# A change to a kernel

A Trainium2 kernel in raw Bass. Each change is traced through the code before it is run; then its result is given, and at the end why.

## The inputs

From the reference program:

~~~python
kernel_name = 'mk_seq_postln_d1_jaxref_r8_3d1109'
~~~

The reference program's inputs, by name, type and shape:

~~~text
L0_attn_x: float32 [4, 256, 256]
L0_attn_w_in: float32 [1280, 256]
L0_attn_w_out: float32 [256, 256]
L0_ffn_gate_w: float32 [64, 256]
L0_ffn_experts_w1: float32 [64, 176, 256]
L0_ffn_experts_w2: float32 [64, 256, 176]
L0_ffn_shared_gate_up: float32 [704, 256]
L0_ffn_shared_down: float32 [256, 352]
~~~

## The kernel

This version passes the check below.

~~~python
from contextlib import ExitStack
import concourse.bass as bass
from concourse import mybir
P = 128
F32 = mybir.dt.float32
BF16 = mybir.dt.bfloat16
U32 = mybir.dt.uint32
I32 = mybir.dt.int32
ALU = mybir.AluOpType
ACT = mybir.ActivationFunctionType
AX_X = mybir.AxisListType.X
B, S, D = 4, 256, 256
T = B * S
TT = T // P
TB = S // P
DC = D // P
HEADS, HD, CHUNK = 16, 16, 64
E, I, K = 64, 176, 6
IH = I // 2
SI = 2 * I
SM = [128, 128, 96]
UNITS = [(n, 0, T // 2) for n in range(3)] + [(n, 2 * S, 3 * S) for n in range(3)] + [(n, 3 * S, T) for n in range(3)]
RMS_EPS, LN_EPS = 1.1920928955078125e-07, 1e-5
W = DC * S
LANE = 2 * HEADS
PMIN, PMAX = 1e-6, 1e6
XC, XV, XI, XW = D, D + E, D + E + 8, D + E + 16
TOP = 2 * E * P
MISS = 8192.0
BIG = 3.0e38
U = 8
UP = U // 2
WP = 12
GROUPS = [1, 1] + [2] * 13 + [1] * 4
IA, IB = P, I - P
ODD = 64
HP = 2 * P + P
G = 4
LAG = 4
C_ID, C_TRI, C_ONE = 0, 128, 256
C_BASE = 384
C_OWN = C_BASE + E
C_IDS = C_OWN + E
C_HS = C_IDS + TT * 8
C_HX = C_HS + DC * LANE
C_TWO, C_EPS, C_RMS = C_HX + 2 * P, C_HX + 2 * P + 1, C_HX + 2 * P + 2
C_END = C_HX + 2 * P + 4
KQ, KK, KV, KA, KG = 0, 1, 2, 3, 4
BK, BV, BA, BG = 1, 2, 3, 4
QIN = (0, 6, 7, 4)
QOUT = (0, 6, 7, 0)
def build(nc, x_tok, x_t, w_in, w_out, gate, w1, w2, gu, down, const, out):
    rows_dram = nc.dram_tensor("slot_rows", [E * P, XW], F32).ap()
    part_dram = nc.dram_tensor("part_rows", [T * K, D], F32).ap()
    with ExitStack() as ctx:
        def sb(name, shape, dt=F32):
            return ctx.enter_context(nc.sbuf_tensor(name, shape, dt))
        def sem(name):
            return ctx.enter_context(nc.semaphore(name))
        bank = [ctx.enter_context(nc.psum_tensor(f"bank{i}", [P, 512], F32)) for i in range(8)]
        cst = sb("cst", [P, C_END])
        xtok = sb("xtok", [P, TT, D])
        xT = sb("xT", [P, B, DC, S])
        win = sb("win", [P, 5, DC, D])
        wout = sb("wout", [P, DC, D])
        gatew = sb("gatew", [P, DC, E])
        guw = sb("guw", [P, DC, 2 * SI])
        downw = sb("downw", [P, 3, D])
        tri = sb("tri", [P, P], BF16)
        ones = sb("ones", [P, P], BF16)
        shared_mem = sb("shared_mem", [P, 18 * W])
        (av0, av1, kk0, kk1, vv0, vv1, gg0, gg1, og0, og1, pref, wk, st, yT) = [
            shared_mem[:, i * W:(i + 1) * W] for i in range(14)]
        qn = [shared_mem[:, (14 + b) * W:(15 + b) * W] for b in range(B)]
        av, kk, vv, gg, og = (av0, av1), (kk0, kk1), (vv0, vv1), (gg0, gg1), (og0, og1)
        sq = (kk1, vv1, gg1, og1)
        xgT, hT, ysb = [shared_mem[:, i * U * D:(i + 1) * U * D].rearrange("p (u d) -> p u d", u=UP if i < 2 else U)
                        for i in range(3)]
        heads = sb("heads", [P, W])
        msq = sb("msq", [P, S])
        rsq = sb("rsq", [P, S])
        res = sb("res", [P, TB, D])
        bst = sb("bst", [P, TB, 6])
        mv = sb("mv", [P, TB, 2])
        rstd = sb("rstd", [P, TB])
        x1 = sb("x1", [P, TT, XW])
        base = sb("base", [P, TT, D])
        x1T = sb("x1T", [P, DC, T])
        top = sb("top", [P, TB, 8])
        ntop = sb("ntop", [P, TB])
        left = sb("left", [P, TB, E])
        lg = sb("lg", [P, TB, E])
        mask = sb("mask", [P, TT, E], BF16)
        ex = sb("ex", [P, TB, E])
        den = sb("den", [P, TB])
        fits = sb("fits", [P, TT, E])
        place_v = sb("place_v", [P, TB, E])
        slot = sb("slot", [P, TT * K], U32)
        sg = [sb(f"sg{i}", [P, 512]) for i in range(2)]
        hsh = sb("hsh", [P, 3, T])
        w1s = sb("w1s", [P, WP - 4, 2 * DC * I])
        w2s = sb("w2s", [P, WP - 4, 3 * D])
        N1, N2 = 2 * DC * I, 3 * D
        inner = hsh[:].rearrange("p n t -> p (n t)")
        spare = [xT[:].rearrange("p b c s -> p (b c s)"), win[:].rearrange("p k c n -> p (k c n)"),
                 inner[:, 0:N1 + N2], inner[:, N1 + N2:2 * (N1 + N2)]]
        w1r = [w1s[:, u, :] for u in range(WP - 4)] + [m[:, 0:N1] for m in spare]
        w2r = [w2s[:, u, :] for u in range(WP - 4)] + [m[:, N1:N1 + N2] for m in spare]
        TD = TT * D
        parts = [xtok[:].rearrange("p t d -> p (t d)"), xT[:].rearrange("p b c s -> p (b c s)"),
                 win[:].rearrange("p k c n -> p (k c n)")[:, 0:TD], hsh[:].rearrange("p n t -> p (n t)")[:, 0:TD],
                 shared_mem[:, 3 * U * D:3 * U * D + TD]]
        parts.append(parts[0])
        xg = sb("xg", [P, U, XW])
        same = sb("same", [P, G, 8])
        found = sb("found", [P, G])
        wts = sb("wts", [P, E])
        rid = sb("rid", [P, E], U32)
        fmv = sb("fmv", [P, TT, 2])
        fstd = sb("fstd", [P, TT])
        fshift = sb("fshift", [P, TT])
        cnt = sb("cnt", [P, E])
        meta = sb("meta", [1, 1], I32)
        over_w = sb("over_w", [P, TT, E])
        over_z = sb("over_z", [P, TT * K], U32)
        over_f = sb("over_f", [P, TT, K])
        ident = cst[:, C_ID:C_ID + P]
        x_loaded = [sem(f"x_loaded{b}") for b in range(B)]
        k_loaded = [sem(f"k_loaded{i}") for i in range(5)]
        loaded = [sem(f"loaded{i}") for i in range(7)]
        LX, LWOUT, LGATE, LGU, LDN, LCST, LDN2 = range(7)
        warm = sem("warm")
        zero_ready = sem("zero_ready")
        rows_zeroed = sem("rows_zeroed")
        tri_ready = sem("tri_ready")
        q_ready = sem("q_ready")
        q_squared = sem("q_squared")
        q_copied = sem("q_copied")
        sumsq_ready = sem("sumsq_ready")
        msq_ready = sem("msq_ready")
        rsq_ready = sem("rsq_ready")
        qscale_ready = sem("qscale_ready")
        qn_ready = sem("qn_ready")
        proj_ready = sem("proj_ready")
        evac = sem("evac")
        kv_ready = sem("kv_ready")
        gated_q_ready = sem("gated_q_ready")
        gated_v_ready = sem("gated_v_ready")
        y_ready = sem("y_ready")
        attn_ready = sem("attn_ready")
        attn_used = sem("attn_used")
        var_ready = sem("var_ready")
        rstd_ready = sem("rstd_ready")
        x1_ready = sem("x1_ready")
        x1t_ready = sem("x1t_ready")
        x1t_copied = sem("x1t_copied")
        logit_ready = sem("logit_ready")
        logit_copied = sem("logit_copied")
        ntop_ready = sem("ntop_ready")
        exp_ready = sem("exp_ready")
        mask_ready = sem("mask_ready")
        rank_ready = sem("rank_ready")
        rank_used = sem("rank_used")
        slot_ready = sem("slot_ready")
        scattered = sem("scattered")
        last_scattered = [sem(f"last_scattered{k}") for k in range(6)]
        sh_gu_ready = sem("sh_gu_ready")
        sh_silu_ready = sem("sh_silu_ready")
        sh_h_ready = sem("sh_h_ready")
        sh_y_ready = sem("sh_y_ready")
        sh_y_used = sem("sh_y_used")
        cnt_ready = sem("cnt_ready")
        meta_ready = sem("meta_ready")
        w_ready = [sem(f"w_ready{u}") for u in range(WP)]
        xg_ready = [sem(f"xg_ready{u}") for u in range(UP)]
        put = [sem(f"put{u}") for u in range(U)]
        found_ready = sem("found_ready")
        xt_ready = sem("xt_ready")
        xt_copied = sem("xt_copied")
        h_ready = sem("h_ready")
        silu_ready = sem("silu_ready")
        ymm_ready = sem("ymm_ready")
        y_copied = sem("y_copied")
        routed_done = sem("routed_done")
        over_zero = sem("over_zero")
        over_zidx = sem("over_zidx")
        over_loaded = sem("over_loaded")
        over_h = sem("over_h")
        over_silu = sem("over_silu")
        over_ymm = sem("over_ymm")
        over_added = sem("over_added")
        over_step = sem("over_step")
        sp_turn = sem("sp_turn")
        parts_loaded = [sem(f"parts_loaded{i}") for i in range(7)]
        parts_used = sem("parts_used")
        fvar_ready = sem("fvar_ready")
        fstd_ready = sem("fstd_ready")
        scale_ready = sem("scale_ready")
        fin_ready = sem("fin_ready")
        fin_last = sem("fin_last")
        out_stored = sem("out_stored")
        dstep = sem("dstep")
        block = ctx.enter_context(nc.Block())
        @block.sync
        def _(sp):
            for kind in (KQ, KA, KK, KV, KG):
                sp.dma_start(win[:, kind], w_in[kind].rearrange("p (c n) -> p c n", c=DC)).then_inc(k_loaded[kind], 16)
                if kind == KQ:
                    sp.dma_start(cst[:], const).then_inc(loaded[LCST], 16)
            sp.dma_start(wout[:], w_out.rearrange("(c p) n -> p c n", p=P)).then_inc(loaded[LWOUT], 16)
            sp.dma_start(xtok[:], x_tok.rearrange("(t p) d -> p t d", p=P)).then_inc(loaded[LX], 16)
            sp.dma_start(gatew[:], gate.rearrange("(c p) n -> p c n", p=P)).then_inc(loaded[LGATE], 16)
            sp.wait_ge(zero_ready, 1)
            sp.dma_start(rows_dram.rearrange("(p n u) w -> p n (u w)", p=P, u=U),
                         xg[:].rearrange("p u w -> p (u w)")[:, None, :].broadcast_to([P, E // U, U * XW])
                         ).then_inc(rows_zeroed, 16)
            sp.dma_start(guw[:], gu.rearrange("(c p) n -> p c n", p=P)).then_inc(loaded[LGU], 16)
            sp.dma_start(downw[:, 0:2, :], down[0:2 * P].rearrange("(c p) n -> p c n", p=P)).then_inc(loaded[LDN], 16)
            sp.dma_start(downw[0:SM[2], 2, :], down[2 * P:SI]).then_inc(loaded[LDN2], 16)
            def load_weights(j):
                sp.dma_start(w1r[j % WP], w1[j * P:(j + 1) * P, :]).then_inc(w_ready[j % WP], 16)
                sp.dma_start(w2r[j % WP], w2[j * P:(j + 1) * P, :]).then_inc(w_ready[j % WP], 16)
            def load_rows(j):
                u = 2 * j % U
                sp.dma_start(xg[:, u:u + 2, :], rows_dram[2 * j * P:2 * (j + 1) * P, :].rearrange("(n p) w -> p n w", p=P)
                             ).then_inc(xg_ready[j % UP], 16)
            for j in range(WP - 2):
                if j == WP - 4:
                    sp.wait_ge(proj_ready, 4 * B)
                load_weights(j)
            sp.wait_ge(scattered, 16 * (TT - TB) * K)
            for j in range(UP):
                if 2 * j < K:
                    for k in range(2 * j, 2 * j + 2):
                        sp.wait_ge(last_scattered[k], 16 * TB)
                load_rows(j)
            for j in range(UP, E // 2):
                sp.wait_ge(xt_ready, j - UP + 1)
                sp.wait_ge(found_ready, (2 * (j - UP) + 1) // G + 1)
                load_rows(j)
                if WP - 2 <= j + 2 < E // 2:
                    if j + 2 < WP:
                        sp.wait_ge(sh_y_used, TT)
                    else:
                        sp.wait_ge(ymm_ready, j + 2 - WP + 1)
                    load_weights(j + 2)
            sp.wait_ge(meta_ready, 1)
            over = sp.value_load(meta[0:1, 0:1], min_val=0, max_val=1)
            with sp.If(over > 0):
                sp.wait_ge(ymm_ready, E // 2)
                with sp.Fori(0, E // 2) as n:
                    sp.dma_start(w1r[0], w1[bass.ds(n * P, P), :]).then_inc(over_loaded, 16)
                    sp.dma_start(w2r[0], w2[bass.ds(n * P, P), :]).then_inc(over_loaded, 16)
                    sp.wait_ge(over_ymm, 2 * TT * n + 2 * TT)
                    sp.sem_inc(sp_turn, 1)
                sp.wait_ge(routed_done, 1)
            rows = part_dram.rearrange("(k p t) d -> k p (t d)", k=K, p=P)
            for k in range(K):
                if k == 0:
                    for e in range(E - K - U + 1, E - K + 1):
                        sp.wait_ge(put[e % U], 16 * (e // U + 1))
                else:
                    sp.wait_ge(put[(E - K + k) % U], 16 * ((E - K + k) // U + 1))
                if k == K - 1:
                    sp.wait_ge(parts_used, 1)
                for h in range(2 if k == K - 1 else 1):
                    n = TD // 2 if k == K - 1 else TD
                    sp.dma_start(parts[k][:, h * n:(h + 1) * n], rows[k][:, h * n:(h + 1) * n]
                                 ).then_inc(parts_loaded[k + h], 16)
            for t in range(TT):
                if t < TT - 1:
                    sp.wait_ge(fin_ready, t + 1)
                else:
                    sp.wait_ge(fin_last, 1)
                sp.dma_start(out[t * P:(t + 1) * P, :], base[:, t, :]).then_inc(out_stored, 16)
            sp.wait_ge(out_stored, 16 * TT)
        @block.gpsimd
        def _(pool):
            nc.gpsimd.memset(xg[:], 0.0).then_inc(zero_ready, 1)
            def gates(b):
                i = b % 2
                pool.wait_ge(evac, 5 * b + 3)
                nc.gpsimd.tensor_tensor(kk[i], kk[i], vv[i], ALU.mult).then_inc(kv_ready, 1)
                pool.wait_ge(evac, 5 * b + 5)
                nc.gpsimd.tensor_tensor(og[i], og[i], vv[i], ALU.mult).then_inc(gated_v_ready, 1)
                pool.wait_ge(qn_ready, b + 1)
                nc.gpsimd.tensor_tensor(gg[i], gg[i], qn[b], ALU.mult).then_inc(gated_q_ready, 1)
            def spread(t, k, done):
                n = t * K + k
                nc.gpsimd.indirect_dma_start(rows_dram, bass.IndirectOffsetOnAxis(ap=slot[:, n:n + 1], axis=0),
                                             x1[:, t, :], None, bounds_check=E * P - 1, oob_is_err=False
                                             ).then_inc(done, 16)
            gates(0)
            gates(1)
            pool.wait_ge(rows_zeroed, 16)
            for t in range(TT - TB):
                pool.wait_ge(slot_ready, t // TB + 1)
                for k in range(K):
                    spread(t, k, scattered)
            pool.wait_ge(slot_ready, B)
            for k in range(K):
                for t in range(TT - TB, TT):
                    spread(t, k, last_scattered[k])
            def put_rows(e):
                pool.wait_ge(found_ready, e // G + 1)
                pool.wait_ge(y_copied, e + 1)
                nc.gpsimd.indirect_dma_start(part_dram, bass.IndirectOffsetOnAxis(ap=rid[:, e:e + 1], axis=0),
                                             ysb[:, e % U, :], None, bounds_check=T * K - 1, oob_is_err=False
                                             ).then_inc(put[e % U], 16)
            for e in range(E):
                put_rows(e)
            for u in range(U):
                pool.wait_ge(put[u], 16 * (E // U))
            pool.wait_ge(meta_ready, 1)
            over = pool.value_load(meta[0:1, 0:1], min_val=0, max_val=1)
            with pool.If(over > 0):
                pool.wait_ge(over_zidx, 5)
                nc.gpsimd.memset(ysb[:, 0, :], 0.0).then_inc(over_zero, 1)
                pool.wait_ge(over_zero, 1)
                for n in range(TT * K):
                    nc.gpsimd.indirect_dma_start(part_dram, bass.IndirectOffsetOnAxis(ap=over_z[:, n:n + 1], axis=0),
                                                 ysb[:, 0, :], None, bounds_check=T * K - 1, oob_is_err=False
                                                 ).then_inc(over_step, 16)
                pool.wait_ge(over_step, 16 * TT * K)
                pool.wait_ge(over_added, E * (TT + 1))
            pool.sem_inc(routed_done, 1)
        @block.scalar
        def _(act):
            for b in range(B):
                act.dma_start(xT[:, b], x_t[b].rearrange("p (c t) -> p c t", c=DC)).then_inc(x_loaded[b], 16)
            act.wait_ge(warm, 1)
            nc.scalar.activation(fstd[:, 0:1], fstd[:, 1:2], ACT.Sqrt)
            for b in range(B):
                act.wait_ge(q_copied, b + 1)
                nc.scalar.activation(sq[b], qn[b], ACT.Square).then_inc(q_squared, 1)
            act.wait_ge(loaded[LCST], 16)
            act.wait_ge(sumsq_ready, B)
            nc.scalar.activation(msq[:], bank[5][:, 0:S], ACT.Sqrt, bias=cst[:, C_RMS:C_RMS + 1]).then_inc(msq_ready, 1)
            def keep_a(b):
                if b >= 2:
                    act.wait_ge(y_ready, b - 1)
                act.wait_ge(proj_ready, 4 * b + 1)
                nc.scalar.activation(av[b % 2][:], bank[BA][:], ACT.Sigmoid, bias=cst[:, C_TWO:C_TWO + 1]).then_inc(evac, 1)
            def keep_k(b):
                act.wait_ge(proj_ready, 4 * b + 2)
                nc.scalar.activation(kk[b % 2][:], bank[BK][:], ACT.Tanh).then_inc(evac, 1)
            def keep_v(b):
                act.wait_ge(proj_ready, 4 * b + 3)
                nc.scalar.activation(vv[b % 2][:], bank[BV][:], ACT.Copy).then_inc(evac, 1)
            def keep_g(b):
                act.wait_ge(proj_ready, 4 * b + 4)
                nc.scalar.activation(gg[b % 2][:], bank[BG][:], ACT.Sigmoid).then_inc(evac, 1)
                nc.scalar.activation(og[b % 2][:], bank[BG][:], ACT.Sigmoid, scale=-1.0).then_inc(evac, 1)
            def root(b):
                act.wait_ge(var_ready, b + 1)
                if b > 0:
                    act.wait_ge(x1_ready, b)
                nc.scalar.activation(rstd[:], mv[:, :, 1], ACT.Sqrt, bias=cst[:, C_EPS:C_EPS + 1]).then_inc(rstd_ready, 1)
            def keep_x1t(b):
                act.wait_ge(x1t_ready, b + 1)
                nc.scalar.activation(x1T[:, :, b * S:(b + 1) * S],
                                     bank[6][:].rearrange("p (c t) -> p c t", c=DC), ACT.Copy).then_inc(x1t_copied, 1)
            def power(b):
                act.wait_ge(ntop_ready, b + 1)
                if b > 0:
                    act.wait_ge(slot_ready, b)
                for i in range(TB):
                    nc.scalar.activation(ex[:, i, :], lg[:, i, :], ACT.Exp,
                                         bias=ntop[:, i:i + 1]).then_inc(exp_ready, 1)
            def shared_gate(n):
                m = SM[n % 3]
                act.wait_ge(sh_gu_ready, 2 * n + 1)
                if n >= 2:
                    act.wait_ge(sh_h_ready, n - 1)
                w = UNITS[n][2] - UNITS[n][1]
                nc.scalar.activation(sg[n % 2][0:m, 0:w], bank[1 + n % 2][0:m, 0:w], ACT.Silu).then_inc(sh_silu_ready, 1)
            keep_a(0)
            keep_k(0)
            keep_v(0)
            keep_g(0)
            keep_a(1)
            keep_k(1)
            root(0)
            keep_v(1)
            keep_g(1)
            keep_x1t(0)
            power(0)
            keep_a(2)
            keep_k(2)
            keep_v(2)
            keep_g(2)
            keep_a(3)
            root(1)
            keep_k(3)
            keep_v(3)
            keep_x1t(1)
            power(1)
            keep_g(3)
            shared_gate(0)
            root(2)
            shared_gate(1)
            keep_x1t(2)
            power(2)
            shared_gate(2)
            shared_gate(3)
            shared_gate(4)
            root(3)
            shared_gate(5)
            keep_x1t(3)
            power(3)
            for n in range(6, 9):
                shared_gate(n)
            def silu(j):
                act.wait_ge(h_ready, j + 1)
                if j >= UP:
                    act.wait_ge(ymm_ready, j - UP + 1)
                nc.scalar.activation(hT[:, j % UP, 0:HP], bank[2 + j % 2][:, 0:HP], ACT.Silu).then_inc(silu_ready, 1)
            def weigh_y(e):
                act.wait_ge(found_ready, e // G + 1)
                if e >= U:
                    act.wait_ge(put[e % U], 16 * (e // U))
                act.wait_ge(ymm_ready, e // 2 + 1)
                nc.scalar.activation(ysb[:, e % U, :], bank[4 + e % 4][:, 0:D], ACT.Copy,
                                     scale=wts[:, e:e + 1]).then_inc(y_copied, 1)
            firsts = [sum(GROUPS[:g]) for g in range(len(GROUPS) + 1)]
            for s in range(1, len(GROUPS) + 2):
                if s <= len(GROUPS):
                    for j in range(firsts[s - 1], firsts[s]):
                        silu(j)
                if s >= 2:
                    for e in range(2 * firsts[s - 2], 2 * firsts[s - 1]):
                        weigh_y(e)
            act.wait_ge(meta_ready, 1)
            over = act.value_load(meta[0:1, 0:1], min_val=0, max_val=1)
            with act.If(over > 0):
                with act.Fori(0, E // 2) as n:
                    for i in range(2):
                        for t in range(TT):
                            act.wait_ge(over_h, 2 * TT * n + i * TT + t + 1)
                            nc.scalar.activation(hT[:, 0, 0:HP], bank[2][:, 0:HP], ACT.Silu).then_inc(over_silu, 1)
            def root_f(g):
                act.wait_ge(fvar_ready, g + 1)
                nc.scalar.activation(fstd[:, g * TB:(g + 1) * TB], fmv[:, g * TB:(g + 1) * TB, 1], ACT.Sqrt,
                                     bias=cst[:, C_EPS:C_EPS + 1]).then_inc(fstd_ready, 1)
            def scale_f(t):
                act.wait_ge(scale_ready, t // TB + 1)
                nc.scalar.activation(base[:, t, :], base[:, t, :], ACT.Identity, bias=fshift[:, t:t + 1],
                                     scale=fstd[:, t:t + 1]).then_inc(fin_ready, 1)
            for g in range(TT // TB):
                root_f(g)
                if g > 0:
                    scale_f(TB * g - 2)
                    scale_f(TB * g - 1)
            scale_f(TT - 2)
        @block.tensor
        def _(pe):
            mm, tp = nc.tensor.matmul, nc.tensor.transpose
            def project(out, kind, b):
                for c2 in range(DC):
                    for c in range(DC):
                        last = mm(out[:, c2 * S:(c2 + 1) * S], win[:, kind, c, c2 * P:(c2 + 1) * P],
                                  xT[:, b, c, :], start=(c == 0), stop=(c == DC - 1))
                return last
            def sum_squares(b):
                pe.wait_ge(q_squared, b + 1)
                for c in range(DC):
                    last = mm(bank[5][b * LANE:(b + 1) * LANE, 0:S],
                              cst[:, C_HS + c * LANE:C_HS + (c + 1) * LANE],
                              sq[b][:, c * S:(c + 1) * S], start=(c == 0), stop=(c == DC - 1))
                last.then_inc(sumsq_ready, 1)
            def spread_scale(b):
                r = slice(b * LANE, (b + 1) * LANE)
                for c in range(DC):
                    last = mm(bank[QOUT[b]][:, c * S:(c + 1) * S], cst[r, C_HX + c * P:C_HX + (c + 1) * P],
                              rsq[r, :], start=True, stop=True)
                last.then_inc(qscale_ready, 1)
            def kind(b, bk, k, done):
                if b == 0:
                    pe.wait_ge(k_loaded[k], 16)
                else:
                    pe.wait_ge(evac, 5 * (b - 1) + done)
                project(bank[bk], k, b).then_inc(proj_ready, 1)
            A_KIND, K_KIND, V_KIND, G_KIND = (BA, KA, 1), (BK, KK, 2), (BV, KV, 3), (BG, KG, 5)
            def attend(b):
                pe.wait_ge(y_ready, b + 1)
                if b == 0:
                    pe.wait_ge(loaded[LWOUT], 16)
                    pe.wait_ge(qn_ready, 3)
                else:
                    pe.wait_ge(attn_used, b)
                for i in range(TB):
                    for c in range(DC):
                        last = mm(bank[7][:, i * D:(i + 1) * D], yT[:, c * S + i * P:c * S + (i + 1) * P],
                                  wout[:, c, :], start=(c == 0), stop=(c == DC - 1))
                last.then_inc(attn_ready, 1)
            def turn_x1(b):
                pe.wait_ge(x1_ready, b + 1)
                if b > 0:
                    pe.wait_ge(x1t_copied, b)
                for i in range(TB):
                    for c in range(DC):
                        last = tp(bank[6][:, c * S + i * P:c * S + (i + 1) * P],
                                  x1[:, b * TB + i, c * P:(c + 1) * P], ident)
                last.then_inc(x1t_ready, 1)
            def logits(b):
                pe.wait_ge(x1t_copied, b + 1)
                if b == 0:
                    pe.wait_ge(loaded[LGATE], 16)
                    pe.wait_ge(msq_ready, 1)
                else:
                    pe.wait_ge(logit_copied, b)
                for i in range(TB):
                    for c in range(DC):
                        last = mm(bank[5][:, i * E:(i + 1) * E], x1T[:, c, b * S + i * P:b * S + (i + 1) * P],
                                  gatew[:, c, :], start=(c == 0), stop=(c == DC - 1))
                last.then_inc(logit_ready, 1)
            def ranks(b):
                pe.wait_ge(mask_ready, b + 1)
                if b == 0:
                    pe.wait_ge(tri_ready, 2)
                else:
                    pe.wait_ge(rank_used, b)
                for i in range(TB):
                    tile = b * TB + i
                    o = bank[0][:, i * E:(i + 1) * E]
                    last = mm(o, tri[:], mask[:, tile, :], start=True, stop=(tile == 0))
                    for k in range(tile):
                        last = mm(o, ones[:], mask[:, k, :], start=False, stop=(k == tile - 1))
                last.then_inc(rank_ready, 1)
            def shared_up(u, part):
                n, t0, t1 = UNITS[u]
                m = SM[n]
                if part == 0:
                    if u == 0:
                        pe.wait_ge(loaded[LGU], 16)
                        pe.wait_ge(evac, 5 * (B - 1) + 2)
                    if u == 1:
                        pe.wait_ge(evac, 5 * B)
                    pe.wait_ge(x1t_copied, t1 // S)
                    if u >= 2:
                        pe.wait_ge(sh_h_ready, u - 1)
                col = part * SI + n * P
                for c in range(DC):
                    last = mm(bank[1 + 2 * part + u % 2][0:m, 0:t1 - t0], guw[:, c, col:col + m], x1T[:, c, t0:t1],
                              start=(c == 0), stop=(c == DC - 1))
                last.then_inc(sh_gu_ready, 1)
            def shared_both(u):
                shared_up(u, 0)
                shared_up(u, 1)
            def shared_down(t):
                if t == 0:
                    pe.wait_ge(loaded[LDN], 16)
                    pe.wait_ge(loaded[LDN2], 16)
                    pe.wait_ge(attn_used, B)
                    pe.wait_ge(x1t_copied, B)
                pe.wait_ge(sh_h_ready, 3 if t < 4 else 6 if t < 6 else 9)
                if t >= 2:
                    pe.wait_ge(sh_y_used, t - 1)
                for n, m in enumerate(SM):
                    last = mm(bank[6 + t % 2][:, 0:D], hsh[0:m, n, t * P:(t + 1) * P], downw[0:m, n, :],
                              start=(n == 0), stop=(n == 2))
                last.then_inc(sh_y_ready, 1)
            pe.wait_ge(k_loaded[KQ], 16)
            for b in range(B):
                pe.wait_ge(x_loaded[b], 16)
                project(bank[QIN[b]], KQ, b).then_inc(q_ready, 1)
            pe.wait_ge(loaded[LCST], 16)
            for b in range(B - 1):
                sum_squares(b)
            kind(0, *A_KIND)
            sum_squares(B - 1)
            kind(0, *K_KIND)
            kind(0, *V_KIND)
            pe.wait_ge(q_copied, B)
            kind(0, *G_KIND)
            pe.wait_ge(rsq_ready, 1)
            for b in range(B - 1):
                spread_scale(b)
            kind(1, *A_KIND)
            kind(1, *K_KIND)
            pe.wait_ge(qn_ready, 1)
            spread_scale(B - 1)
            attend(0)
            kind(1, *V_KIND)
            kind(1, *G_KIND)
            turn_x1(0)
            logits(0)
            kind(2, *A_KIND)
            ranks(0)
            kind(2, *K_KIND)
            kind(2, *V_KIND)
            kind(2, *G_KIND)
            kind(3, *A_KIND)
            attend(1)
            kind(3, *K_KIND)
            kind(3, *V_KIND)
            turn_x1(1)
            logits(1)
            kind(3, *G_KIND)
            ranks(1)
            shared_both(0)
            attend(2)
            shared_both(1)
            turn_x1(2)
            logits(2)
            shared_up(2, 0)
            ranks(2)
            shared_up(2, 1)
            shared_both(3)
            attend(3)
            shared_both(4)
            shared_both(5)
            turn_x1(3)
            logits(3)
            shared_down(0)
            shared_down(1)
            ranks(3)
            for u in range(6, 9):
                shared_both(u)
            for t in range(2, TT):
                shared_down(t)
            pe.wait_ge(rank_used, B)
            for k in range(TT):
                last = mm(bank[5][:, 0:E], ones[:], mask[:, k, :], start=(k == 0), stop=(k == TT - 1))
            last.then_inc(cnt_ready, 1)
            def turn_x(j):
                pe.wait_ge(xg_ready[j % UP], 16 * (j // UP + 1))
                if j >= 2:
                    pe.wait_ge(xt_copied, j - 1)
                for i in range(2):
                    for c in range(DC):
                        last = tp(bank[j % 2][:, i * D + c * P:i * D + (c + 1) * P],
                                  xg[:, (2 * j + i) % U, c * P:(c + 1) * P], ident)
                last.then_inc(xt_ready, 1)
            def up_first(j):
                pe.wait_ge(w_ready[j % WP], 32 * (j // WP + 1))
                if j >= 2:
                    pe.wait_ge(silu_ready, j - 1)
                if j == 0:
                    pe.wait_ge(meta_ready, 1)
                    pe.wait_ge(sh_h_ready, 9)
                pe.wait_ge(xt_copied, j + 1)
                for i in range(2):
                    for c in range(DC):
                        w = (i * DC + c) * I
                        mm(bank[2 + j % 2][:, i * P:(i + 1) * P], w1r[j % WP][:, w:w + IA],
                           xgT[:, j % UP, i * D + c * P:i * D + (c + 1) * P], start=(c == 0), stop=(c == DC - 1))
            def up_rest(j):
                for c in range(DC):
                    for i in range(2):
                        w = (i * DC + c) * I
                        last = mm(bank[2 + j % 2][i * ODD:i * ODD + IB, 2 * P:3 * P], w1r[j % WP][:, w + IA:w + I],
                                  xgT[:, j % UP, i * D + c * P:i * D + (c + 1) * P], start=(c == 0), stop=(c == DC - 1))
                last.then_inc(h_ready, 1)
            def down_first(j):
                pe.wait_ge(silu_ready, j + 1)
                for i in range(2):
                    mm(bank[4 + (2 * j + i) % 4][:, 0:D], hT[:, j % UP, i * P:(i + 1) * P], w2r[j % WP][:, i * D:(i + 1) * D],
                       start=True, stop=False)
            def down_rest(j):
                for i in range(2):
                    r = slice(i * ODD, i * ODD + IB)
                    last = mm(bank[4 + (2 * j + i) % 4][:, 0:D], hT[r, j % UP, 2 * P:3 * P], w2r[j % WP][r, 2 * D:3 * D],
                              start=False, stop=True)
                last.then_inc(ymm_ready, 1)
            firsts = [sum(GROUPS[:g]) for g in range(len(GROUPS) + 1)]
            pairs = [range(firsts[g], firsts[g + 1]) for g in range(len(GROUPS))]
            for s in range(len(GROUPS) + 2):
                if s < len(GROUPS) and s != 1:
                    for j in pairs[s]:
                        turn_x(j)
                if 1 <= s <= len(GROUPS):
                    for j in pairs[s - 1]:
                        up_first(j)
                if s >= 2:
                    if s == 3:
                        pe.wait_ge(sh_y_used, TT)
                    if s >= 4:
                        pe.wait_ge(y_copied, 2 * firsts[s - 1] - 4)
                    for j in pairs[s - 2]:
                        down_first(j)
                if 1 <= s <= len(GROUPS):
                    for j in pairs[s - 1]:
                        up_rest(j)
                if s >= 2:
                    for j in pairs[s - 2]:
                        down_rest(j)
                if s == 1:
                    turn_x(1)
            over = pe.value_load(meta[0:1, 0:1], min_val=0, max_val=1)
            with pe.If(over > 0):
                pe.wait_ge(y_copied, E)
                with pe.Fori(0, E // 2) as n:
                    pe.wait_ge(over_loaded, 32 * n + 32)
                    for i in range(2):
                        r = slice(i * ODD, i * ODD + IB)
                        for t in range(TT):
                            for c in range(DC):
                                mm(bank[2][:, i * P:(i + 1) * P], w1r[0][:, (i * DC + c) * I:(i * DC + c) * I + IA],
                                   x1T[:, c, t * P:(t + 1) * P], start=(c == 0), stop=(c == DC - 1))
                            for c in range(DC):
                                last = mm(bank[2][r, 2 * P:3 * P], w1r[0][:, (i * DC + c) * I + IA:(i * DC + c + 1) * I],
                                          x1T[:, c, t * P:(t + 1) * P], start=(c == 0), stop=(c == DC - 1))
                            last.then_inc(over_h, 1)
                            pe.wait_ge(over_silu, 2 * TT * n + i * TT + t + 1)
                            pe.wait_ge(over_added, 2 * (TT + 1) * n + i * (TT + 1) + t + 1)
                            mm(bank[6][:, 0:D], hT[:, 0, i * P:(i + 1) * P], w2r[0][:, i * D:(i + 1) * D],
                               start=True, stop=False)
                            last = mm(bank[6][:, 0:D], hT[r, 0, 2 * P:3 * P], w2r[0][r, 2 * D:3 * D],
                                      start=False, stop=True)
                            last.then_inc(over_ymm, 1)
        @block.vector
        def _(dve):
            v = nc.vector
            steps = [0]
            def link(ins):
                steps[0] += 1
                ins.then_inc(dstep, 1)
                dve.wait_ge(dstep, steps[0])
            v.memset(fstd[:, 1:2], 1.0).then_inc(warm, 1)
            link(v.memset(heads[:], 0.0))
            link(v.memset(heads[:].rearrange("p (n s) -> p n s", s=CHUNK)[:, :, 0], 1.0))
            link(v.memset(top[:, :, 6:8], BIG))
            for b in range(B):
                dve.wait_ge(q_ready, b + 1)
                v.tensor_copy(qn[b], bank[QIN[b]][:]).then_inc(q_copied, 1)
            dve.wait_ge(loaded[LCST], 16)
            v.tensor_copy(tri[:], cst[:, C_TRI:C_TRI + P]).then_inc(tri_ready, 1)
            v.tensor_copy(ones[:], cst[:, C_ONE:C_ONE + P]).then_inc(tri_ready, 1)
            link(v.tensor_copy(x1[:, :, XI:XI + 8], cst[:, C_IDS:C_IDS + TT * 8].rearrange("p (t k) -> p t k", k=8)))
            def scale_q(b):
                dve.wait_ge(qscale_ready, b + 1)
                v.tensor_tensor(qn[b], qn[b], bank[QOUT[b]][:], ALU.mult).then_inc(qn_ready, 1)
            def prefix(b):
                a = av[b % 2]
                dve.wait_ge(evac, 5 * b + 1)
                link(v.tensor_scalar(a[:], a[:], 0.6, 0.9995, ALU.max, ALU.min))
                link(v.tensor_tensor_scan(pref, heads[:], a[:], 0.0, ALU.max, ALU.mult))
                link(v.memset(a[:, S:S + 1], 0.0))
            def recur(b):
                i = b % 2
                if b < 2:
                    dve.wait_ge(kv_ready, b + 1)
                else:
                    dve.wait_ge(evac, 5 * b + 3)
                    link(v.tensor_tensor(kk[i], kk[i], vv[i], ALU.mult))
                link(v.scalar_tensor_tensor(wk, pref, PMIN, kk[i], ALU.min, ALU.mult))
                link(v.tensor_tensor_scan(st, av[i][:], wk, 0.0, ALU.mult, ALU.add))
            def gate_state(b):
                i = b % 2
                if b < 2:
                    dve.wait_ge(gated_q_ready, b + 1)
                    dve.wait_ge(gated_v_ready, b + 1)
                else:
                    dve.wait_ge(evac, 5 * b + 5)
                    link(v.tensor_tensor(gg[i], gg[i], qn[b], ALU.mult))
                    link(v.tensor_tensor(og[i], og[i], vv[i], ALU.mult))
                link(v.scalar_tensor_tensor(wk, st, PMAX, gg[i], ALU.mult, ALU.mult))
                if b > 0:
                    dve.wait_ge(attn_ready, b)
                v.tensor_tensor(yT, wk, og[i], ALU.add).then_inc(y_ready, 1)
            def moments(b):
                dve.wait_ge(attn_ready, b + 1)
                if b == 0:
                    dve.wait_ge(loaded[LX], 16)
                v.tensor_tensor(res[:], bank[7][:].rearrange("p (t d) -> p t d", t=TB),
                                xtok[:, b * TB:(b + 1) * TB, :], ALU.add).then_inc(attn_used, 1)
                dve.wait_ge(attn_used, b + 1)
                for i in range(TB):
                    link(v.bn_stats(bst[:, i, :], res[:, i, :]))
                for i in range(TB):
                    ins = v.bn_aggr(mv[:, i, :], bst[:, i, :])
                ins.then_inc(var_ready, 1)
            def norm(b):
                dve.wait_ge(rstd_ready, b + 1)
                link(v.reciprocal(rstd[:], rstd[:]))
                for i in range(TB):
                    ins = v.tensor_scalar(x1[:, b * TB + i, 0:D], res[:, i, :], mv[:, i, 0:1], rstd[:, i:i + 1],
                                          ALU.subtract, ALU.mult)
                ins.then_inc(x1_ready, 1)
                dve.wait_ge(x1_ready, b + 1)
            def choose(b):
                dve.wait_ge(logit_ready, b + 1)
                if b > 0:
                    dve.wait_ge(exp_ready, TB * b)
                v.tensor_copy(lg[:], bank[5][:, 0:TB * E].rearrange("p (t e) -> p t e", t=TB)).then_inc(logit_copied, 1)
                dve.wait_ge(logit_copied, b + 1)
                for i in range(TB):
                    link(v.max(left[:, i, 0:8], lg[:, i, :]))
                v.tensor_scalar(ntop[:], left[:, :, 0], -1.0, None, ALU.mult).then_inc(ntop_ready, 1)
                link(v.tensor_copy(top[:, :, 0:6], left[:, :, 0:6]))
                for i in range(TB):
                    link(v.match_replace(left[:, i, :], top[:, i, :], lg[:, i, :], -BIG))
                v.tensor_scalar(mask[:, b * TB:(b + 1) * TB, :], left[:], -0.5 * BIG, None, ALU.is_lt).then_inc(mask_ready, 1)
                dve.wait_ge(mask_ready, b + 1)
            def place(b):
                t0, t1 = b * TB, (b + 1) * TB
                m = mask[:, t0:t1, :]
                dve.wait_ge(exp_ready, TB * (b + 1))
                for i in range(TB):
                    link(v.scalar_tensor_tensor(ex[:, i, :], ex[:, i, :], 1.0, mask[:, t0 + i, :], ALU.mult, ALU.mult,
                                                accum_out=den[:, i:i + 1]))
                link(v.reciprocal(den[:], den[:]))
                for i in range(TB):
                    link(v.tensor_scalar(x1[:, t0 + i, XC:XC + E], ex[:, i, :], den[:, i:i + 1], None, ALU.mult))
                dve.wait_ge(rank_ready, b + 1)
                rank = bank[0][:, 0:TB * E].rearrange("p (t e) -> p t e", t=TB)
                link(v.scalar_tensor_tensor(fits[:, t0:t1, :], rank, P - 0.5, m, ALU.is_lt, ALU.mult))
                v.tensor_tensor(place_v[:], cst[:, None, C_BASE:C_BASE + E].broadcast_to([P, TB, E]), rank,
                                ALU.subtract).then_inc(rank_used, 1)
                dve.wait_ge(rank_used, b + 1)
                link(v.tensor_tensor(place_v[:], place_v[:], fits[:, t0:t1, :], ALU.mult))
                for i in range(TB):
                    link(v.max(x1[:, t0 + i, XV:XV + 8], place_v[:, i, :]))
                v.tensor_scalar(slot[:, t0 * K:t1 * K].rearrange("p (t k) -> p t k", k=K), x1[:, t0:t1, XV:XV + K],
                                -1.0, float(TOP), ALU.mult, ALU.add).then_inc(slot_ready, 1)
            def shared_h(u):
                n, t0, t1 = UNITS[u]
                m = SM[n]
                dve.wait_ge(sh_gu_ready, 2 * u + 2)
                dve.wait_ge(sh_silu_ready, u + 1)
                v.tensor_tensor(hsh[0:m, n, t0:t1], sg[u % 2][0:m, 0:t1 - t0],
                                bank[3 + u % 2][0:m, 0:t1 - t0], ALU.mult).then_inc(sh_h_ready, 1)
            def add_shared(t):
                dve.wait_ge(sh_y_ready, t + 1)
                v.tensor_tensor(base[:, t, :], x1[:, t, 0:D], bank[6 + t % 2][:, 0:D], ALU.add).then_inc(sh_y_used, 1)
            dve.wait_ge(msq_ready, 1)
            v.reciprocal(rsq[:], msq[:]).then_inc(rsq_ready, 1)
            prefix(0)
            recur(0)
            for b in range(B - 1):
                scale_q(b)
            gate_state(0)
            scale_q(B - 1)
            prefix(1)
            moments(0)
            norm(0)
            choose(0)
            place(0)
            recur(1)
            gate_state(1)
            prefix(2)
            moments(1)
            norm(1)
            recur(2)
            choose(1)
            place(1)
            gate_state(2)
            shared_h(0)
            prefix(3)
            moments(2)
            shared_h(1)
            norm(2)
            recur(3)
            choose(2)
            place(2)
            gate_state(3)
            shared_h(2)
            shared_h(3)
            moments(3)
            shared_h(4)
            norm(3)
            shared_h(5)
            choose(3)
            place(3)
            for u in range(6, 9):
                shared_h(u)
            for t in range(TT):
                add_shared(t)
            dve.wait_ge(cnt_ready, 1)
            link(v.tensor_scalar(cnt[:], bank[5][:, 0:E], P + 0.5, None, ALU.is_gt))
            link(v.tensor_reduce(found[:, 0:1], cnt[:], AX_X, ALU.max))
            v.tensor_copy(meta[:], found[0:1, 0:1]).then_inc(meta_ready, 1)
            dve.wait_ge(meta_ready, 1)
            def look(g):
                u = g * G % U
                for j in range(G // 2):
                    dve.wait_ge(xg_ready[u // 2 + j], 16 * (g * G // U + 1))
                own = cst[:, C_OWN + g * G:C_OWN + (g + 1) * G]
                link(v.tensor_tensor(same[:], xg[:, u:u + G, XV:XV + 8], own[:, :, None].broadcast_to([P, G, 8]),
                                     ALU.is_equal))
                link(v.tensor_tensor(same[:], same[:], xg[:, u:u + G, XI:XI + 8], ALU.mult))
                link(v.tensor_reduce(found[:], same[:], AX_X, ALU.add))
                for j in range(G):
                    e = g * G + j
                    v.tensor_copy(wts[:, e:e + 1], xg[:, u + j, XC + e:XC + e + 1])
                v.tensor_scalar(rid[:, g * G:(g + 1) * G], found[:], MISS, None, ALU.add).then_inc(found_ready, 1)
            def keep_x(j):
                if j >= UP:
                    dve.wait_ge(h_ready, j - UP + 1)
                dve.wait_ge(xt_ready, j + 1)
                v.tensor_copy(xgT[:, j % UP, :], bank[j % 2][:, 0:2 * D]).then_inc(xt_copied, 1)
            for j in range(E // 2):
                keep_x(j)
                if 2 * j % G == 0:
                    look(2 * j // G)
            over_n = dve.value_load(meta[0:1, 0:1], min_val=0, max_val=1)
            with dve.If(over_n > 0):
                v.tensor_scalar(over_w[:], fits[:], -1.0, 1.0, ALU.mult, ALU.add).then_inc(over_zidx, 1)
                v.tensor_scalar(over_f[:], x1[:, :, XV:XV + K], 0.5, -MISS, ALU.is_lt, ALU.mult).then_inc(over_zidx, 1)
                dve.wait_ge(over_zidx, 2)
                v.tensor_tensor(over_w[:], over_w[:], x1[:, :, XC:XC + E], ALU.mult).then_inc(over_zidx, 1)
                v.tensor_tensor(over_f[:], over_f[:], x1[:, :, XI:XI + K], ALU.add).then_inc(over_zidx, 1)
                dve.wait_ge(over_zidx, 4)
                v.tensor_scalar(over_z[:].rearrange("p (t k) -> p t k", k=K), over_f[:], 2 * MISS, None,
                                ALU.add).then_inc(over_zidx, 1)
                dve.wait_ge(over_zidx, 5)
                with dve.Fori(0, E // 2) as n:
                    for i in range(2):
                        e = bass.ds(n * 2 + i, 1)
                        v.tensor_copy(found[:, 0:1], over_w[:, 0, e]).then_inc(over_added, 1)
                        for t in range(TT):
                            dve.wait_ge(over_ymm, 2 * TT * n + i * TT + t + 1)
                            v.scalar_tensor_tensor(base[:, t, :], bank[6][:, 0:D], over_w[:, t, e], base[:, t, :],
                                                   ALU.mult, ALU.add).then_inc(over_added, 1)
            flat = base[:].rearrange("p t d -> p (t d)")
            for k in range(K - 1):
                dve.wait_ge(parts_loaded[k], 16)
                v.tensor_tensor(flat, flat, parts[k], ALU.add).then_inc(parts_used, 1)
                dve.wait_ge(parts_used, k + 1)
            def last_add(g):
                dve.wait_ge(parts_loaded[K - 1 + g // 2], 16)
                c = slice(g * TB * D, (g + 1) * TB * D)
                link(v.tensor_tensor(flat[:, c], flat[:, c], parts[K - 1][:, c], ALU.add))
                for i in range(TB):
                    link(v.bn_stats(bst[:, i, :], base[:, g * TB + i, :]))
                for i in range(TB):
                    ins = v.bn_aggr(fmv[:, g * TB + i, :], bst[:, i, :])
                ins.then_inc(fvar_ready, 1)
            def scale(g):
                r = fstd[:, g * TB:(g + 1) * TB]
                dve.wait_ge(fstd_ready, g + 1)
                link(v.reciprocal(r, r))
                v.scalar_tensor_tensor(fshift[:, g * TB:(g + 1) * TB], fmv[:, g * TB:(g + 1) * TB, 0], -1.0, r,
                                       ALU.mult, ALU.mult).then_inc(scale_ready, 1)
            for g in range(TT // TB):
                last_add(g)
                if g > 0:
                    scale(g - 1)
            scale(TT // TB - 1)
            dve.wait_ge(scale_ready, TT // TB)
            t = TT - 1
            v.tensor_scalar(base[:, t, :], base[:, t, :], fmv[:, t, 0:1], fstd[:, t:t + 1],
                            ALU.subtract, ALU.mult).then_inc(fin_last, 1)
def constants():
    import numpy as np
    c = np.zeros((P, C_END), np.float32)
    p = np.arange(P)
    c[:, C_ID:C_ID + P] = np.eye(P)
    c[:, C_TRI:C_TRI + P] = p[:, None] < p[None, :]
    c[:, C_ONE:C_ONE + P] = 1.0
    c[:, C_BASE:C_BASE + E] = TOP - P * np.arange(E)
    c[:, C_OWN:C_OWN + E] = TOP - P * np.arange(E) - p[:, None]
    ids = np.zeros((P, TT, 8))
    ids[:, :, 0:K] = np.arange(K) * T + p[:, None, None] * TT + np.arange(TT)[None, :, None] - MISS
    c[:, C_IDS:C_IDS + TT * 8] = ids.reshape(P, TT * 8)
    c[:, C_TWO] = 2.0
    c[:, C_EPS] = LN_EPS
    c[:, C_RMS] = RMS_EPS
    for n in range(DC):
        head = n * (P // HD) + p // HD
        for half in range(2):
            c[p, C_HS + n * LANE + half * HEADS + head] = 1.0 / HD
        for b in range(B):
            c[b * LANE + head, C_HX + n * P + p] = 1.0
    return c
def kernel(**inputs):
    import numpy as np
    import concourse.bacc as bacc
    from concourse.bass_utils import run_bass_kernel_spmd
    nc = bacc.Bacc("TRN2", target_bir_lowering=False, num_devices=1)
    x = np.ascontiguousarray(inputs["L0_attn_x"]).reshape(T, D)
    w1 = np.asarray(inputs["L0_ffn_experts_w1"])
    w2 = np.asarray(inputs["L0_ffn_experts_w2"])
    turned = w2.transpose(0, 2, 1)
    pairs = np.zeros((E // 2, P, 3, D), np.float32)
    for i in range(2):
        pairs[:, :, i] = turned[i::2, 0:IA]
        pairs[:, i * ODD:i * ODD + IB, 2] = turned[i::2, IA:I]
    pairs = pairs.reshape(E // 2 * P, 3 * D)
    arrays = {
        "x_tok": x,
        "x_t": x.reshape(B, S, DC, P).transpose(0, 3, 2, 1).reshape(B, P, DC * S),
        "w_in": np.asarray(inputs["L0_attn_w_in"]).reshape(5, D, DC, P).transpose(0, 3, 2, 1).reshape(5, P, DC * D),
        "w_out": np.asarray(inputs["L0_attn_w_out"]).T,
        "gate": np.asarray(inputs["L0_ffn_gate_w"]).T,
        "w1": w1.reshape(E // 2, 2, I, DC, P).transpose(0, 4, 1, 3, 2).reshape(E // 2 * P, 2 * DC * I),
        "w2": pairs,
        "gu": np.asarray(inputs["L0_ffn_shared_gate_up"]).T,
        "down": np.asarray(inputs["L0_ffn_shared_down"]).T,
        "const": constants(),
    }
    arrays = {k: np.ascontiguousarray(a) for k, a in arrays.items()}
    aps = [nc.dram_tensor(k, a.shape, F32, kind="ExternalInput").ap() for k, a in arrays.items()]
    out = nc.dram_tensor("out", [T, D], F32, kind="ExternalOutput").ap()
    build(nc, *aps, out)
    r = run_bass_kernel_spmd(nc, [arrays], core_ids=[0])
    return r.results[0]["out"].reshape(B, S, D)
~~~

## The check

Each version is built for the chip and then run in the instruction-level simulator with its race detector on. The run must end, and the outputs must be finite and agree with the reference within bounds. A version can fail by a data race, a semaphore race, a deadlock, NaN or inf, wrong values, a read of memory that it has not written, or a refusal by the build. The simulator fills memory that was never written with NaN and refuses most reads of bytes that still belong to an earlier tile. The race detector takes semaphore waits and drains, with what follows from them, as order. Queue order serves between TensorE's matmuls and transposes, except in the row-tile case below; on another engine it does not order a compute instruction's write after an earlier compute instruction's read, whatever the distance. It also counts as data races, when nothing orders them, two engines on one PSUM bank and 32-partition quadrant, reads included; two matmuls from different row tiles of one tiling mode into one bank and quadrant; and two Pool instructions in which different Q7 cores both read or both write the same 16 partitions, the cores being counted from each operand's start partition. A wait on an engine's compute instruction covers its earlier compute instructions. Most reads of SBUF or PSUM bytes last written under another tensor's name are refused, padding included.

## Change 1, to the kernel above

~~~diff
--- before.py
+++ after.py
@@ -36,7 +36,7 @@
 ODD = 64
 HP = 2 * P + P
 G = 4
-LAG = 4
+EARLY = 2
 C_ID, C_TRI, C_ONE = 0, 128, 256
 C_BASE = 384
 C_OWN = C_BASE + E
@@ -121,6 +121,9 @@
         fshift = sb("fshift", [P, TT])
         cnt = sb("cnt", [P, E])
         meta = sb("meta", [1, 1], I32)
+        far = sb("far", [P, 8])
+        far_c = sb("far_c", [8, 1])
+        far_n = sb("far_n", [8, 1], I32)
         over_w = sb("over_w", [P, TT, E])
         over_z = sb("over_z", [P, TT * K], U32)
         over_f = sb("over_f", [P, TT, K])
@@ -171,6 +174,9 @@
         sh_y_used = sem("sh_y_used")
         cnt_ready = sem("cnt_ready")
         meta_ready = sem("meta_ready")
+        far_ready = sem("far_ready")
+        far_turned = sem("far_turned")
+        far_known = sem("far_known")
         w_ready = [sem(f"w_ready{u}") for u in range(WP)]
         xg_ready = [sem(f"xg_ready{u}") for u in range(UP)]
         put = [sem(f"put{u}") for u in range(U)]
@@ -255,12 +261,14 @@
                     sp.sem_inc(sp_turn, 1)
                 sp.wait_ge(routed_done, 1)
             rows = part_dram.rearrange("(k p t) d -> k p (t d)", k=K, p=P)
+            sp.wait_ge(far_known, 1)
+            sp.wait_ge(ymm_ready, E // 2 - WP + 4)
             for k in range(K):
-                if k == 0:
-                    for e in range(E - K - U + 1, E - K + 1):
+                if k < EARLY:
+                    sp.wait_ge(y_copied, sp.value_load(far_n[k:k + 1, 0:1], min_val=U + 1, max_val=E + U))
+                else:
+                    for e in range(E - K + k - (U - 1 if k == EARLY else 0), E - K + k + 1):
                         sp.wait_ge(put[e % U], 16 * (e // U + 1))
-                else:
-                    sp.wait_ge(put[(E - K + k) % U], 16 * ((E - K + k) // U + 1))
                 if k == K - 1:
                     sp.wait_ge(parts_used, 1)
                 for h in range(2 if k == K - 1 else 1):
@@ -430,6 +438,9 @@
                 if s >= 2:
                     for e in range(2 * firsts[s - 2], 2 * firsts[s - 1]):
                         weigh_y(e)
+            for u in range(U):
+                act.wait_ge(put[u], 16 * (E // U))
+                act.sem_inc(y_copied, 1)
             act.wait_ge(meta_ready, 1)
             over = act.value_load(meta[0:1, 0:1], min_val=0, max_val=1)
             with act.If(over > 0):
@@ -619,6 +630,8 @@
                 shared_both(u)
             for t in range(2, TT):
                 shared_down(t)
+            pe.wait_ge(far_ready, 1)
+            tp(bank[5][0:8, P:2 * P], far[:], ident).then_inc(far_turned, 1)
             pe.wait_ge(rank_used, B)
             for k in range(TT):
                 last = mm(bank[5][:, 0:E], ones[:], mask[:, k, :], start=(k == 0), stop=(k == TT - 1))
@@ -865,8 +878,14 @@
             place(3)
             for u in range(6, 9):
                 shared_h(u)
-            for t in range(TT):
+            add_shared(0)
+            v.tensor_reduce(far[:], x1[:, :, XV:XV + 8].rearrange("p t k -> p k t"), AX_X, ALU.min).then_inc(far_ready, 1)
+            for t in range(1, TT):
                 add_shared(t)
+            dve.wait_ge(far_turned, 1)
+            link(v.tensor_reduce(far_c[:], bank[5][0:8, P:2 * P], AX_X, ALU.min))
+            link(v.tensor_scalar(far_c[:], far_c[:], -1.0 / P, TOP / P + 0.505 + U, ALU.mult, ALU.add))
+            v.tensor_scalar(far_n[:], far_c[:], float(E + U), None, ALU.min).then_inc(far_known, 1)
             dve.wait_ge(cnt_ready, 1)
             link(v.tensor_scalar(cnt[:], bank[5][:, 0:E], P + 0.5, None, ALU.is_gt))
             link(v.tensor_reduce(found[:, 0:1], cnt[:], AX_X, ALU.max))
~~~

### Trace

1. Hunks in order.
- `LAG` (unused) becomes `EARLY = 2`.
- New SBUF tensors `far` [128,8], `far_c` [8,1], `far_n` [8,1] int32.
- New semaphores `far_ready`, `far_turned`, `far_known`.
- SP: waits on `far_known` and `ymm_ready >= 24`; loads of `parts[0]`, `parts[1]` wait on `y_copied` at a value loaded from `far_n[k]`; k = 2..5 wait on `put`.
- ACT: eight `put[u] >= 128` waits, each followed by `sem_inc(y_copied, 1)`.
- PE: transpose of `far` into `bank[5][0:8, 128:256]` ahead of the count matmuls into `bank[5][:, 0:64]`.
- DVE: a min-reduce of `x1[:, :, XV:XV+8]` into `far`, a reduce of `bank[5][0:8, P:2*P]`, two scalar ops giving `far_n`.

2. Writers of the new names. `x1[:, t, XV:XV+8]` is written by `link(v.max(x1[:, t0 + i, XV:XV + 8], place_v[:, i, :]))` in `place(0..3)`, all linked before the new reduce. `far` is written whole, then `far_ready` releases the transpose. `far_c` follows `far_turned`; both ops are linked; `far_n` is read by SP after `far_known`. The transpose is fp32 [128,8] to [8,128] in PSUM at partition 0, the same form as `turn_x1`'s with a narrower input. All bytes have a writer under their own name.

3. Does the transpose's write to bank 5 meet an earlier reader? The last reader is `choose(3)`'s `tensor_copy(lg[:], bank[5]...)`, followed by `dve.wait_ge(logit_copied, 4)`. `far_ready` comes from a later DVE instruction, and PE waits on it. Ordered.

4. PE after the transpose:
`tp(bank[5][0:8, P:2 * P], far[:], ident).then_inc(far_turned, 1)`
`pe.wait_ge(rank_used, B)`
eight `mm(bank[5][:, 0:E], ones[:], mask[:, k, :], ...)`, the last incrementing `cnt_ready`.
`rank_used` reached 4 in `place(3)`, before `far_ready`, so that wait adds nothing. The matmuls write bank 5, partitions 0..127, quadrants 0 to 3. Transpose then matmuls: both TensorE, full 128-row tile, queue order serves. The first matmul's `start=True` clears written-bits of the bank, not data, so columns 128..255 keep the transposed values.

5. DVE on the same bank:
`dve.wait_ge(far_turned, 1)`
`link(v.tensor_reduce(far_c[:], bank[5][0:8, P:2 * P], AX_X, ALU.min))`
This reads bank 5, partitions 0..7, quadrant 0. Is it ordered after the count matmuls? `far_turned` covers the transpose and earlier PE work only; the matmuls come later. `dve.wait_ge(cnt_ready, 1)` stands three instructions after the reduce. The DVE waits just before it are `sh_y_ready` up to 8 in `add_shared(1..7)`, and `shared_down(7)` precedes the transpose on PE. No wait puts the read after the matmuls.

6. Is it ordered before them? Between the transpose and the last count matmul PE waits only on `rank_used`. It never waits on `far_known` or `dstep`. Its next waits (`xg_ready`, `meta_ready`) come after the matmuls. So PE writes of columns 0..63 and the DVE read of columns 128..255 share bank 5, quadrant 0, with no order either way. The Trainium skill, "PSUM — Partial Sum Buffer", states that two engines on one bank and quadrant collide even at disjoint columns, and the check counts that as a data race. The missing order is in the program text, so it holds on every schedule.

7. Can the run reach this point, or does it lock first? PE's `shared_down(t)` waits `sh_y_used >= t-1`; t = 7 needs 6. DVE runs `add_shared(0)`, the reduce with `far_ready`, then `add_shared(1..7)`, each needing `sh_y_ready >= t+1`, which PE gives before it reaches `far_ready`. PE passes `far_ready`, transposes, DVE passes `far_turned`. No cycle; the conflict of step 6 is reached before any expert trip, since `up_first(0)` needs `meta_ready`.

8. The value in `far_n`. A slot value is v = 16384 − 128e − rank, rank 0..127. `max` sorts descending, so column k is the k-th smallest expert; the minimum over tiles and partitions gives the largest e used at k. `far_c` = e + rank/128 + 8.505. For rank 0 that is e + 8.505, for rank 127 e + 9.497. Rounding to nearest gives e + 9 throughout; truncation would give e + 8 for rank under 64. The Trainium skill does not say how this conversion rounds. A dropped token gives v = 0, 136.5, clamped to 72.

9. What `y_copied >= e + 9` means. `weigh_y(e+8)` raises it to e + 9 and waits `put[e % 8] >= 16*((e+8)//8)`, i.e. `put_rows(e)` landed. Earlier `weigh_y` calls cover earlier experts. For e = 20: value 29, `weigh_y(28)` waits `put[4] >= 48`, which is experts 4, 12, 20. For e = 63: value 72, the last tail increment. With truncation e + 8 would cover only e − 1, a second, possible race that would come much later.

10. The tail increments on ACT. `act.sem_inc(y_copied, 1)` is a sequencer instruction; the Trainium skill, "PSUM — Partial Sum Buffer", warns that such an increment does not wait for earlier engine work. First trip: `put[0] >= 128` needs `put_rows(56)`, which needed `y_copied >= 57`. It does not need `weigh_y(63)`. The increment may then land while `weigh_y(63)` is in flight, taking `y_copied` to 64 early. `put_rows(63)` waits `y_copied >= 64` and would read `ysb[:, 7, :]` unwritten for that trip. Different increments can meet that wait: a possible semaphore race, at the end of the expert loop, long after step 6.

11. SP's other waits. k = 2: e from 64−6+2−7 = 53 to 60, all eight `put` semaphores; rank-2 choices of six sorted experts have e ≤ 60. k = 3, 4, 5: e = 61, 62, 63. Covered. `parts[1]` is `xT`, which holds `w1r[8]`, `w2r[8]`, last loaded for pair 20 (8, 20; 32 does not exist); `ymm_ready >= 24` covers pair 20's matmuls. `parts[2]` (`win`, pair 21) is likewise covered. `parts[3]` (`hsh`, slots 10 and 11: pairs 22, 23) needs 24, met exactly. `parts[4]` lies at 6144..8191 of `shared_mem`, past `ysb`, which ends at 6144. `parts[0]` is `xtok`, last read in `moments(3)`, before `far_known`.

12. The early loads read all of `rows[0]` and `rows[1]` of `part_dram` while indirect puts for later experts still write `part_dram`. Their indices for valid rows fall in other k blocks when `far_n` is right; how the detector bounds an indirect write is not in the printed lines. This too lies after step 6.

13. Build legality: `value_load` from `far_n[1:2, 0:1]` reads partition 1, and `wait_ge` takes a register value, as `over_ymm` waits do inside `Fori`. Whether `value_load` accepts a nonzero partition is not in the printed lines. Space grows by under 100 bytes per partition.

14. Weighing. First and certain on every schedule: DVE's reduce of `bank[5][0:8, P:2*P]` against PE's count matmuls into `bank[5][:, 0:E]`, same bank and quadrant, unordered (steps 5, 6). Later and only possible: the `y_copied` semaphore race (step 10), the rounding and indirect-write questions (steps 9, 12). The forecast is a data race on PSUM bank 5.

Verdict before the run: it fails with a data race (chance of passing: 4 in 100).

### Result

The version failed with a data race.

~~~text
PsumBankConflict: PSUM bank conflict (core 0): DVE READ(bank5) and the earlier PE WRITE(bank5) both use PSUM bank 5, partitions 0-31, and nothing orders them: the earlier instruction is PE instruction #249 and engine DVE is only synchronized with PE instructions through #241.
Prior Instruction I-1938 :  PE Matmult out=[dt.float32@bank5_set:[[512, 128], [1, 64]]] in=[dt.bfloat16@mask_set+448:[[512, 128], [1, 64]], dt.bfloat16@ones_set:[[128, 128], [1, 128]]] start_tensor_calc=False stop_tensor_calc=True tile_size=(128, 128) tile_position=(0, 0)  update:S[cnt_ready]++1
Current Instruction I-3258 : DVE TensorReduce wait:S[far_turned]>=1 out=[dt.float32@far_c_set:[[1, 8], [1, 1]]] in=[dt.float32@bank5_set+128:[[512, 8], [1, 128]]] op=AluOpType.min axis=AxisListType.X  update:S[dstep]++1
~~~

## Trying a fix

Steps 5 and 6 found this fault. PE #241 is the transpose that `far_turned` covers, and #249, I-1938, is the eighth count matmul; DVE's I-3258 reads partitions 0-7 unordered against it. Waiting on `cnt_ready` first supplies order. Step 10's early increments need a wait too.

~~~diff
--- before.py
+++ after.py
@@ -439,4 +439,5 @@
                     for e in range(2 * firsts[s - 2], 2 * firsts[s - 1]):
                         weigh_y(e)
+            act.wait_ge(y_copied, E)
             for u in range(U):
                 act.wait_ge(put[u], 16 * (E // U))
@@ -884,8 +885,8 @@
                 add_shared(t)
             dve.wait_ge(far_turned, 1)
+            dve.wait_ge(cnt_ready, 1)
             link(v.tensor_reduce(far_c[:], bank[5][0:8, P:2 * P], AX_X, ALU.min))
             link(v.tensor_scalar(far_c[:], far_c[:], -1.0 / P, TOP / P + 0.505 + U, ALU.mult, ALU.add))
             v.tensor_scalar(far_n[:], far_c[:], float(E + U), None, ALU.min).then_inc(far_known, 1)
-            dve.wait_ge(cnt_ready, 1)
             link(v.tensor_scalar(cnt[:], bank[5][:, 0:E], P + 0.5, None, ALU.is_gt))
             link(v.tensor_reduce(found[:, 0:1], cnt[:], AX_X, ALU.max))
~~~

`cnt_ready` follows the transpose and all count matmuls, whose clearing leaves columns 128 to 255 intact. PE next writes bank 5 behind `meta_ready`, so no cycle or new conflict appears. Waiting for `y_copied` at 64 puts the eight tail increments after every `weigh_y`. Open risks are the rounding into `far_n`, `value_load` at partition 1, and how the detector treats register-valued waits; passing looks likely. Chance of passing: 80 in 100.

The patched version passed the check.

The run confirms that nothing else stops the simulator check; the patched version was not run on a chip. The `cnt_ready` wait cures the fault and gives up only the overlap of the reduce and the two operations after it with the count matmuls, leaving the `far_turned` wait redundant. Having PE wait on the reduce before the count matmuls would also serve. The reduce itself reads partitions 0 to 7; partitions 0-31 in the message are the quadrant that holds them.

## Why change 1 failed

The deciding rule comes from the check and from the Trainium skill, "PSUM — Partial Sum Buffer": two engines on one bank and quadrant must be ordered, even at disjoint columns. Before the change, `dve.wait_ge(cnt_ready, 1)` preceded DVE's read of the counts; the new reduce was put ahead of that wait.

On a chip the result is at risk whenever the two accesses overlap in time: that page reports a collision error and, for the reader, mostly wrong data (not run here).

The trace in hindsight. Steps 5 and 6 decided it, and they hold.

Steps 12 and 13 rested on behaviour outside the printed lines. The build of the failing version already settles step 13: `value_load` from partition 1 is accepted. The early loads of step 12 were reached only in the patched version, where the detector raised no objection to them.

The possible semaphore race of step 10 was not reached in the failing run. The patched version puts `act.wait_ge(y_copied, E)` ahead of the tail increments, so they follow every increment that `put_rows` counts; no run shows whether the check would have reported it. The rounding doubt of steps 8 and 9 remains, since the `0.505` offset is kept; the simulator pass settles nothing about the chip's conversion.

To carry over. When a change adds an access to a PSUM bank, list every access by another engine to the same bank and quadrant, whichever columns it uses. Each of them must be ordered before the new access or after it. A wait on the producer of the bytes read does not order what the producer's engine issues later.
